# A change to a kernel

A Trainium2 kernel in raw Bass. Each change is traced through the code before it is run; then its result is given, and at the end why.

## The inputs

From the reference program:

~~~python
kernel_name = 'mk_flamingo_gated_d1_seqx_r8_e5e71d'
~~~

The reference program's inputs, by name, type and shape:

~~~text
x: float32 [32, 128, 128]
ctx_2048: float32 [32, 128, 256]
mask_BxS2_fk1: float32 [32, 128]
g_xattn: float32 [1]
g_ffn: float32 [1]
L0_xattn_W_src: float32 [256, 256]
L0_xattn_b_src: float32 [256]
L0_xattn_W_tgt: float32 [128, 128]
L0_xattn_b_tgt: float32 [128]
L0_xattn_W_out: float32 [128, 256]
L0_xattn_b_out: float32 [128]
L0_ffn_router_w: float32 [8, 128]
L0_ffn_w1: float32 [8, 128, 512]
L0_ffn_w2: float32 [8, 512, 128]
~~~

## The kernel

This version passes the check below. Parts that the changes do not touch are left out, as marked.

~~~python
from contextlib import ExitStack
import concourse.bass as bass
from concourse import mybir
F32 = mybir.dt.float32
BF16 = mybir.dt.bfloat16
U32 = mybir.dt.uint32
I32 = mybir.dt.int32
F32R = mybir.dt.float32r
ALU = mybir.AluOpType
ACT = mybir.ActivationFunctionType
AX = mybir.AxisListType
BATCH = 32
T = 128
D = 128
SRC = 256
FCH = SRC // 128
HEADS = 8
HD = D // HEADS
HALF = HEADS // 2
VPAD = 32
EXPERTS = 8
HID = 512
HCH = HID // 128
GROUP = 4
GROUPS = BATCH // GROUP
EPS = 1e-5
SCALE = float(HD) ** -0.5
MASKED = 1e30
LAG_PROJ = 4
LAG_SCORE = 6
LAG_PV = 7
LAG_O = 8
LAG_OUT = 3
LAG_ROUTE = 4
LAG_SEND = 5
STEADY = LAG_SEND
DRAINED = GROUPS + LAG_SEND
ROW = D + 2
# ... lines 39 to 41 left out
RING = 8
XRING = 4
LAG_UP = 2
LAG_HT = 3
LAG_DOWN = 4
SLOTS = -(-(PICKS // 128 + EXPERTS - 1) // RING) * RING
SPARE = SLOTS - PICKS // 128
NOWHERE = 1 << 20
W1_STEPS = range(2 * GROUP, 2 * GROUP + EXPERTS)
# ... lines 51 to 60 left out
def sequence(g, k, lag):
    n = GROUP * g + (k - lag)
    if isinstance(n, int) and not 0 <= n < BATCH:
        return None
    return n
def group(g, lag):
    n = g - lag
    if isinstance(n, int) and not 0 <= n < GROUPS:
        return None
    return n
def outbox(G):
    shared = GROUPS - LAG_ROUTE
    if not isinstance(G, int) or G <= shared:
        return 0, G
    i = (G - shared) % 2
    return i, (G - shared - i) // 2 + (shared if i == 0 else 0)
# ... lines 77 to 89 left out
def wait(eng, sem, value):
    if not isinstance(value, int) or value > 0:
        eng.wait_ge(sem, value)
def gated_cross_attention_moe(nc, x, ctxT, mask, weights, vectors, w1, w2, ident_c, tables_c,
                              integers_c, rows, picked, out):
    with ExitStack() as stack:
# ... lines 96 to 101 left out
        ident = sb("ident", [128, 128])
        tables = sb("tables", [128, HEADS + SLOTS + EXPERTS + 128 + EXPERTS * EXPERTS])
        headmask = tables[:, 0:HEADS]
# ... lines 105 to 111 left out
        strict_b = sb("strict_b", [128, 128], BF16)
        ones_b = sb("ones_b", [128, 128], BF16)
# ... lines 114 to 116 left out
        wsrc = wts[:, 0:FCH * SRC].rearrange("p (c o) -> p c o", c=FCH)
        wtgt = wts[:, FCH * SRC:FCH * SRC + D]
        wout = wts[:, FCH * SRC + D:FCH * SRC + 3 * D]
        router = wts[:, FCH * SRC + 3 * D:FCH * SRC + 3 * D + 128]
        bkey = wts[:, FCH * SRC + 3 * D + 128:FCH * SRC + 3 * D + 129]
# ... lines 122 to 126 left out
        wout_g = sb("wout_g", [128, 2, D])
        bout_g = sb("bout_g", [128, D])
        tgates = sb("tgates", [128, 2])
        w1s = sb("w1s", [128, EXPERTS, HID])
# ... lines 131 to 139 left out
        ctxs = sb("ctxs", [128, GROUP, FCH, T])
        xn = sb("xn", [128, GROUP, D])
        xnT = sb("xnT", [128, 2, T])
        kT = sb("kT", [128, 2, T])
        qT = sb("qT", [128, 2, T])
        kblk = sb("kblk", [128, 2, HEADS, T])
        vals = sb("vals", [128, 4, HEADS, VPAD])
        prob = sb("prob", [128, 2, HEADS, T])
        probT = sb("probT", [128, 2, HEADS, T])
        rowmax = sb("rowmax", [128, 2, HEADS])
        oT = sb("oT", [128, 2, T])
        rsum = sb("rsum", [128, 2, HEADS])
        on = sb("on", [128, GROUP, D])
        onT = sb("onT", [128, GROUP, T])
# ... lines 154 to 163 left out
        rs2 = sb("rs2", [128, GROUP])
        mr2 = sb("mr2", [128, GROUP])
        x2n = sb("x2n", [128, GROUP, D])
# ... lines 167 to 180 left out
        sel_b = sb("sel_b", [128, GROUP, EXPERTS], BF16)
        before = sb("before", [128, EXPERTS], BF16)
        picks = sb("picks", [128, EXPERTS])
# ... lines 184 to 187 left out
        xr = sb("xr", [128, 2, 2, GROUP, ROW])
# ... lines 189 to 202 left out
        w1h = sb("w1h", [128, EXPERTS, HID], F32R)
# ... lines 204 to 213 left out
        ps_score = [bank("ps_score0"), bank("ps_score1")]
        ps_pT = [bank("ps_pT0"), bank("ps_pT1")]
        ps_xT = bank("ps_xT")
        ps_proj = bank("ps_proj")
        ps_o = bank("ps_o")
        ps_tail = bank("ps_tail")
# ... lines 220 to 227 left out
        s_ffnw = sem("s_ffnw")
        s_x = sem("s_x")
        s_ctx = [sem(f"s_ctx{i}") for i in range(GROUP)]
# ... lines 231 to 233 left out
        s_setup = sem("s_setup")
        s_pad0 = sem("s_pad0")
        s_pen = sem("s_pen")
        s_late = sem("s_late")
# ... lines 238 to 245 left out
        s_xnT = sem("s_xnT")
        s_proj = sem("s_proj")
        s_k = sem("s_k")
        s_q = sem("s_q")
        s_v = sem("s_v")
        s_xo = sem("s_xo")
        s_kb = sem("s_kb")
        s_sc = sem("s_sc")
        s_max = sem("s_max")
        s_cen = sem("s_cen")
        s_exp = sem("s_exp")
        s_pT = sem("s_pT")
        s_pTs = sem("s_pTs")
        s_pv = sem("s_pv")
        s_oT = sem("s_oT")
        s_o = sem("s_o")
        s_rsum = sem("s_rsum")
        s_on = sem("s_on")
        s_onTp = sem("s_onTp")
        s_onT = sem("s_onT")
        s_oproj = sem("s_oproj")
# ... lines 267 to 271 left out
        s_mr2 = sem("s_mr2")
        s_x2n = sem("s_x2n")
        s_x2Tp = sem("s_x2Tp")
        s_x2nT = sem("s_x2nT")
        s_xr = sem("s_xr")
        s_lg = sem("s_lg")
        s_rt = sem("s_rt")
        s_lexp = sem("s_lexp")
        s_rank = sem("s_rank")
        s_pos = sem("s_pos")
        s_send = [sem(f"s_send{i}") for i in range(2)]
# ... lines 283 to 285 left out
        s_w1h = sem("s_w1h")
# ... lines 287 to 299 left out
        s_yb = [sem(f"s_yb{i}") for i in range(GROUPS)]
# ... lines 301 to 303 left out
        ROUTE = 23
        SELECTED = 18
        STATS = 2 * GROUP
        POS = 5
        SEND = 16 * 2 * GROUP
# ... lines 309 to 315 left out
        def flat(ap):
            return ap.rearrange("p a b -> p (a b)")
        def heads(ap):
            return ap.rearrange("p (h s) -> p h s", h=HALF)
# ... lines 320 to 323 left out
        def _(sp):
# ... lines 325 to 330 left out
            sp.dma_start(ident[:, :], ident_c).then_inc(s_ident, 16)
            sp.dma_start(wts[:, :], weights).then_inc(s_wts, 16)
            sp.dma_start(vecs[:, :], vectors.broadcast_to([128, 2 * D + 2])).then_inc(s_wts, 16)
            for b in range(2):
                sp.dma_start(ctxs[:, b, :, :], ctxT[:, b, :, :]).then_inc(s_ctx[b], 16)
            sp.dma_start(maskbc[:, 0:GT], mask_v[:, 0:GT].broadcast_to([128, GT])).then_inc(s_mask0, 16)
            sp.dma_start(tables[:, :], tables_c).then_inc(s_tables, 16)
            sp.dma_start(maskrow[:, :], mask_v).then_inc(s_tables, 16)
            for b in range(2, GROUP):
                sp.dma_start(ctxs[:, b, :, :], ctxT[:, b, :, :]).then_inc(s_ctx[b], 16)
            sp.wait_ge(s_x, 16)
            sp.dma_start(xs[:, GROUP:2 * GROUP, :], x_v[:, GROUP:2 * GROUP, :]).then_inc(s_x, 16)
            sp.dma_start(maskbc[:, GT:BATCH * T], mask_v[:, GT:BATCH * T]
                         .broadcast_to([128, BATCH * T - GT])).then_inc(s_mask, 16)
            sp.dma_start(integers[:, :], integers_c).then_inc(s_ints, 16)
            sp.dma_start(w1s[:, :, :], w1.rearrange("e d h -> d e h")).then_inc(s_ffnw, 16)
            def loads(g, next_x):
# ... lines 348 to 351 left out
                for b in range(GROUP):
                    sp.wait_ge(s_proj, GROUP * g + (b - GROUP + 1))
                    sp.dma_start(ctxs[:, b, :, :],
                                 ctxT[:, bass.ds(GROUP * g + b, 1), :, :]
                                 .rearrange("p o c t -> p (o c) t")).then_inc(s_ctx[b], 16)
# ... lines 357 to 359 left out
            for e in range(EXPERTS):
                sp.dma_start(w2s[:, e, :, :], w2[e, :, :].rearrange("(c p) d -> p c d", p=128)
                             ).then_inc(s_ffnw, 16)
            sp.wait_ge(s_pad0, 2)
            sp.dma_start(rows[EXPERTS * REGION:EXPERTS * REGION + 128 * SPARE, :]
                         .rearrange("(i p) c -> p i c", p=128),
                         padrow[:, :].unsqueeze(1).broadcast_to([128, SPARE, ROW])).then_inc(s_pads, 16)
# ... lines 367 to 372 left out
            for i, used in (outbox(GROUPS - 2), outbox(GROUPS - 1)):
                sp.wait_ge(s_send[i], SEND * (used + 1))
            def load(j, r, first):
                at = row_of(slot_row[0:1, j:j + 1] if isinstance(j, int)
# ... lines 377 to 387 left out
            for G in range(GROUPS):
                sp.dma_start(yb[G], picked_v[:, GROUP * G:GROUP * (G + 1), :, :]).then_inc(s_yb[G], 16)
            sp.wait_ge(s_out, 16 * GROUPS)
        @block.gpsimd
        def _(pool):
            nc.gpsimd.memset(minus_half[:, :], -0.5).then_inc(s_zero, 1)
            nc.gpsimd.memset(onesrow[:, :], 0.0).then_inc(s_zero, 1)
            nc.gpsimd.memset(vals[:, :, :, :], 0.0).then_inc(s_zero, 1)
# ... lines 396 to 398 left out
            nc.gpsimd.memset(vals[:, :, :, HD:HD + 1], 1.0).then_inc(s_pool0, 1)
            def step(g, k):
                G = group(g, 0)
                if k == 1 and G is not None:
# ... lines 403 to 408 left out
                    nc.gpsimd.tensor_tensor(mr1[:, :], nm1[:, :], rs1[:, :], ALU.mult).then_inc(s_mr1, 1)
                if isinstance(g, int) and (g, k) == (0, 2):
                    pool.wait_ge(s_tables, 32)
                    nc.gpsimd.tensor_scalar(penalty[0:1, :], maskrow[:, :], -1.0, MASKED,
                                            ALU.add, ALU.mult).then_inc(s_pen, 1)
                G = group(g, LAG_OUT)
                if k == 2 and G is not None:
                    pool.wait_ge(s_ln2, G + 1)
                    wait(pool, s_x2n, GROUP * G)
                    nc.gpsimd.tensor_tensor(rs2[:, :], ve2[:, :], minus_half[:, :],
                                            ALU.pow).then_inc(s_rs2, 1)
# ... lines 420 to 430 stand in the diff
                    for b in range(GROUP):
                        nc.gpsimd.indirect_dma_start(
# ... lines 433 to 447 stand in the diff
                        pool.wait_ge(s_setup, 2)
                    pool.wait_ge(s_xn, GROUP * G + GROUP)
                    nc.gpsimd.tensor_tensor(
                        xs[:, bass.ds(GROUP * G, GROUP), :], xs[:, bass.ds(GROUP * G, GROUP), :],
                        bout_g[:, :].unsqueeze(1).broadcast_to([128, GROUP, D]),
                        ALU.add).then_inc(s_xb, 1)
            bound = pool.to_reg(PICKS - 1)
            carriers = []
            def settled():
                carriers.append(None)
                c = len(carriers) % 32
                return nc.gpsimd.tensor_tensor(pscratch[0:1, c:c + 1], minus_half[0:1, 0:1],
                                               minus_half[0:1, 0:1], ALU.add)
            each_step(pool, step)
            def send(j, r):
# ... lines 463 to 465 left out
                nc.gpsimd.indirect_dma_start(
                    out=picked, out_offset=bass.IndirectOffsetOnAxis(
                        ap=xg[:, r, D + 1:D + 2].bitcast(I32), axis=0),
# ... lines 469 to 476 left out
        def _(act):
            act.wait_ge(s_wts, 32)
            nc.scalar.activation(tgates[:, :], gates, ACT.Tanh).then_inc(s_gate, 1)
            def normalise(G, seqs_of, dst, mr, rs, done):
                for b in seqs_of:
                    nc.scalar.activation(
                        dst[:, b, :], xs[:, bass.ds(GROUP * G + b, 1), :].rearrange("p o d -> p (o d)"),
                        ACT.Identity, bias=mr[:, b:b + 1], scale=rs[:, b:b + 1]).then_inc(done, 1)
            def step(g, k):
                n = sequence(g, k, LAG_PROJ)
                if n is not None:
                    act.wait_ge(s_xT, n + 1)
# ... lines 489 to 494 stand in the diff
                    wait(act, s_oproj, G)
                    nc.scalar.activation(flat(onT[:, :, :]), ps_tail[:, :], ACT.Copy).then_inc(s_onT, 1)
                if k == 3 and G is not None:
                    act.wait_ge(s_x2Tp, G + 1)
# ... lines 499 to 551 stand in the diff
                    wait(act, s_xT, GROUP * (G - 1) + 2)
                    normalise(G, range(2), xn, mr1, rs1, s_xn)
                if k == 3 and G is not None:
                    wait(act, s_xT, GROUP * G)
                    normalise(G, range(2, GROUP), xn, mr1, rs1, s_xn)
            each_step(act, step)
            def work(q, r):
                j = slot_of(q, r, 0)
                if j is not None:
                    act.wait_ge(f_xT, j + 1)
                    wait(act, f_up, j - XRING + 1)
                    nc.scalar.activation(xh[:, r % XRING, :], ps_x[r % 2][:, 0:128],
                                         ACT.Copy).then_inc(f_xh, 1)
                j = slot_of(q, r, LAG_UP)
                if j is not None:
# ... lines 567 to 569 left out
                    nc.scalar.activation(hid[:, i, :, :], heads(ps_score[i][:, :]),
                                         ACT.Gelu).then_inc(f_gelu, 1)
            each_slot(act, work)
            for G in range(GROUPS):
# ... lines 574 to 577 left out
        def _(dve):
# ... lines 579 to 583 left out
            def statistics(G, s, st, mv, ve, nm, done, used):
                wait(dve, used, GROUP * G)
# ... lines 586 to 594 left out
                nc.vector.tensor_scalar(nm[:, :], mv[:, :, 0], -1.0, None, ALU.mult).then_inc(done[0], 1)
                nc.vector.tensor_scalar(ve[:, :], mv[:, :, 1], EPS, None, ALU.add).then_inc(done[1], 1)
            def early_setup():
                dve.wait_ge(s_gate, 1)
                nc.vector.tensor_scalar(flat(wout_g[:, :, :]), wout, tgates[:, 0:1], None,
                                        ALU.mult).then_inc(s_setup, 1)
                nc.vector.tensor_scalar(bout_g[:, :], bout, tgates[:, 0:1], None,
                                        ALU.mult).then_inc(s_setup, 1)
            def late_setup():
                nc.vector.memset(padrow[:, 0:D], 0.0).then_inc(s_pad0, 1)
                nc.vector.memset(before[:, :], 0.0).then_inc(s_late, 1)
                nc.vector.memset(ones_b[:, :], 1.0).then_inc(s_late, 1)
                nc.vector.memset(rsum[:, :, :], 1.0).then_inc(s_late, 1)
                dve.wait_ge(s_tables, 32)
                dve.wait_ge(s_ints, 16)
                nc.vector.tensor_copy(padrow[:, D:ROW].bitcast(I32), padmeta).then_inc(s_pad0, 1)
                nc.vector.tensor_copy(strict_b[:, :], strict).then_inc(s_late, 1)
                nc.vector.tensor_scalar(regions[:, :], iota8, float(REGION), None, ALU.mult).then_inc(s_late, 1)
                dve.wait_ge(s_late, 5)
                settled()
            def routing(G):
                at = [0]
                def then(ins):
                    at[0] += 1
                    ins.then_inc(s_rt, 1)
                def done(count):
                    dve.wait_ge(s_rt, ROUTE * G + count)
                def per_expert(ap):
                    return ap.unsqueeze(2).broadcast_to([128, GROUP, EXPERTS])
                def first():
# ... lines 625 to 628 left out
                    then(nc.vector.tensor_tensor(lcen[:, :, :], logits, per_expert(lmax[:, :]),
                                                 ALU.subtract))
# ... lines 631 to 634 left out
                    then(nc.vector.tensor_reduce(lsum[:, :], lexp[:, :, :], AX.X, ALU.add))
# ... lines 636 to 644 left out
                    then(nc.vector.tensor_tensor(topp[:, :, :], top[:, :, 0:2],
                                                 linv[:, :].unsqueeze(2).broadcast_to([128, GROUP, 2]),
                                                 ALU.mult))
                def second():
                    assert at[0] == 14
                    experts = iota8.unsqueeze(1).broadcast_to([128, GROUP, EXPERTS])
                    done(13)
                    wait(dve, s_pos, POS * G)
# ... lines 653 to 656 left out
                    then(nc.vector.scalar_tensor_tensor(tsum[:, :], topp[:, :, 0], 1e-9, topp[:, :, 1],
                                                        ALU.add, ALU.add))
                    done(16)
                    then(nc.vector.tensor_tensor(sel_b[:, :, :], sel[:, 0, :, :], sel[:, 1, :, :],
                                                 ALU.add))
                    assert at[0] == SELECTED
# ... lines 663 to 665 left out
                    then(nc.vector.tensor_reduce(picks[:, :], sel_b[:, :, :].rearrange("p b e -> p e b"),
                                                 AX.X, ALU.add))
                    done(19)
                    then(nc.vector.tensor_scalar(tw[:, :], tinv[:, :], tgates[:, 1:2], None, ALU.mult))
                    box, used = outbox(G)
                    wait(dve, s_send[box], SEND * used)
                    then(nc.vector.tensor_copy(
                        xr[:, box, :, :, D + 1].bitcast(I32),
                        dest[:, bass.ds(GROUP * G, GROUP), :].rearrange("p b k -> p k b")))
                    done(21)
                    then(nc.vector.tensor_tensor(
                        xr[:, box, :, :, D].rearrange("p k b -> p b k"), topp[:, :, :],
                        tw[:, :].unsqueeze(2).broadcast_to([128, GROUP, 2]), ALU.mult))
# ... lines 679 to 703 stand in the diff
                    at[0] += 1
                    ins.then_inc(s_plan, 1)
                    dve.wait_ge(s_plan, at[0])
                dve.wait_ge(s_total, 1)
                then(nc.vector.tensor_copy(total[:, :], ps_tail[:, 0:EXPERTS]))
                then(nc.vector.tensor_tensor(prow[:, :], total[:, :], regions[:, :], ALU.add))
                then(nc.vector.tensor_copy(pad_row[:, :], prow[:, :]))
                then(nc.vector.tensor_scalar(srow[:, 0:BATCH], iota[:, 0:BATCH], 128.0, None, ALU.mult))
                then(nc.vector.tensor_tensor(
                    more[:, :, :], total[:, :].unsqueeze(2).broadcast_to([128, EXPERTS, BATCH]),
                    srow[:, 0:BATCH].unsqueeze(1).broadcast_to([128, EXPERTS, BATCH]), ALU.is_gt))
                then(nc.vector.tensor_reduce(nslots[:, :], more[:, :, :], AX.X, ALU.add))
                then(nc.vector.tensor_tensor(
                    upto[:, :, :], below,
                    nslots[:, :].unsqueeze(1).broadcast_to([128, EXPERTS, EXPERTS]), ALU.mult))
                then(nc.vector.tensor_reduce(ends[:, :], upto[:, :, :], AX.X, ALU.add))
                then(nc.vector.tensor_tensor(
                    past[:, :, :], iota[:, 0:SLOTS].unsqueeze(2).broadcast_to([128, SLOTS, EXPERTS]),
                    ends[:, :].unsqueeze(1).broadcast_to([128, SLOTS, EXPERTS]), ALU.is_ge))
                then(nc.vector.tensor_tensor(
                    gone[:, :, :], past[:, :, :],
                    nslots[:, :].unsqueeze(1).broadcast_to([128, SLOTS, EXPERTS]), ALU.mult))
                then(nc.vector.tensor_reduce(sexp[:, :], past[:, :, :], AX.X, ALU.add))
                then(nc.vector.tensor_reduce(sgone[:, :], gone[:, :, :], AX.X, ALU.add))
                then(nc.vector.tensor_tensor(srow[:, :], iota[:, 0:SLOTS], sgone[:, :], ALU.subtract))
                then(nc.vector.tensor_scalar(sgone[:, :], srow[:, :], 128.0, None, ALU.mult))
                then(nc.vector.scalar_tensor_tensor(slot_row[:, :], sexp[:, :], float(REGION),
                                                    sgone[:, :], ALU.mult, ALU.add))
                then(nc.vector.tensor_scalar(slot_exp[:, :], sexp[:, :], float(EXPERTS - 1), None,
                                             ALU.min))
# ... lines 734 to 742 stand in the diff
                    wait(dve, s_cen, 2 * (n - 1))
                    for h in range(2):
                        dve.wait_ge(s_sc, 2 * n + (h + 1))
# ... lines 746 to 760 stand in the diff
                    o3 = ps_o[:, 0:2 * T].rearrange("p (h c) -> p h c", c=VPAD)
                    dve.wait_ge(s_o, n + 1)
                    wait(dve, s_on, n - 1)
                    nc.vector.reciprocal(rsum[:, r, :], o3[:, :, HD]).then_inc(s_rsum, 1)
                    dve.wait_ge(s_rsum, n + 1)
                    wait(dve, s_onTp, g - LAG_O // GROUP)
                    nc.vector.tensor_tensor(
# ... lines 768 to 773 stand in the diff
                    cols = bass.ds(n * T, T)
                    if isinstance(n, int) and n in (0, GROUP):
                        dve.wait_ge(s_mask0 if n == 0 else s_mask, 16)
                    dve.wait_ge(s_k, n + 1)
                    wait(dve, s_sc, 2 * (n - 1))
                    nc.vector.scalar_tensor_tensor(qT[:, r, :], ps_proj[:, T:2 * T], bqry,
                                                   maskbc[:, cols], ALU.add, ALU.mult).then_inc(s_q, 1)
                    wait(dve, s_pv, n - 3)
                    nc.vector.tensor_tensor(
                        vals[:, (k - LAG_PROJ) % 4, :, 0:HD],
                        ps_proj[:, 2 * T:3 * T].rearrange("p (h c) -> p h c", c=HD),
                        bval.rearrange("p (h c) -> p h c", c=HD), ALU.add).then_inc(s_v, 1)
# ... lines 786 to 791 stand in the diff
                    statistics(G, s_st1, st1, mv1, ve1, nm1, (s_nm1, s_ln1), s_xn)
                G = group(g, LAG_OUT)
                if k == 1 and G is not None:
                    dve.wait_ge(s_oproj, G + 1)
                    wait(dve, s_xo, GROUP * G + GROUP)
                    x4 = xs[:, bass.ds(GROUP * G, GROUP), :]
                    nc.vector.tensor_tensor(x4, seqs(ps_tail[:, :]), x4, ALU.add).then_inc(s_x2, 1)
                    dve.wait_ge(s_x2, G + 1)
                    statistics(G, s_st2, st2, mv2, ve2, nm2, (s_nm2, s_ln2), s_x2n)
                G = group(g, LAG_ROUTE)
                if k == 2 and G is not None:
                    parts[:] = routing(G)
                    parts[0]()
                if isinstance(g, int) and (g, k) == (0, 1):
                    early_setup()
                if isinstance(g, int) and (g, k) == (1, 0):
                    late_setup()
                if isinstance(g, int) and GROUP * g + k in W1_STEPS:
                    e = GROUP * g + k - W1_STEPS[0]
                    dve.wait_ge(s_w1h, e + 1)
                    nc.vector.tensor_tensor(w1l[:, e, :], w1s[:, e, :], w1h[:, e, :].bitcast(F32),
                                            ALU.subtract).then_inc(s_w1l, 1)
            each_step(dve, step)
            plan()
            def work(q, r):
                j = slot_of(q, r, 0)
                if j is not None:
                    dve.wait_ge(f_xh, j + 1)
                    wait(dve, f_up, j - XRING + 1)
                    nc.vector.tensor_tensor(xl[:, r % XRING, :], ps_x[r % 2][:, 0:128],
                                            xh[:, r % XRING, :].bitcast(F32),
                                            ALU.subtract).then_inc(f_xl, 1)
                j = slot_of(q, r, LAG_HT)
                if j is not None:
# ... lines 826 to 828 left out
                    nc.vector.tensor_copy(hidT[:, i, :, :], heads(ps_pT[i][:, :])).then_inc(f_hTs, 1)
                j = slot_of(q, r, LAG_DOWN)
                if j is not None:
# ... lines 832 to 834 left out
                    nc.vector.tensor_scalar(yo[:, i, :], ps_y[i % 2][:, 0:D], xg[:, i, D:D + 1], None,
                                            ALU.mult).then_inc(f_y, 1)
            each_slot(dve, work)
            for G in range(GROUPS):
                x4 = xs[:, GROUP * G:GROUP * (G + 1), :]
                dve.wait_ge(s_yb[G], 16)
                nc.vector.tensor_tensor(x4, x4, yb[G][:, :, 0, :], ALU.add).then_inc(s_y1, 1)
                dve.wait_ge(s_y1, G + 1)
                nc.vector.tensor_tensor(x4, x4, yb[G][:, :, 1, :], ALU.add).then_inc(s_y2, 1)
        @block.tensor
        def _(pe):
            pe.wait_ge(s_ident, 16)
            def step(g, k):
                n = sequence(g, k, LAG_PROJ)
                if n is not None:
                    pe.wait_ge(s_xn, n + 1)
# ... lines 851 to 863 stand in the diff
                    if isinstance(n, int) and n == 0:
                        pe.wait_ge(s_pen, 1)
                    pe.wait_ge(s_q, n + 1)
                    pe.wait_ge(s_kb, n + 1)
                    for h in range(2):
                        wait(pe, s_cen, 2 * n + (h - 1))
                        nc.tensor.matmul(ps_score[h][:, :], qT[:, r, :],
                                         flat(kblk[:, r, HALF * h:HALF * (h + 1), :]),
                                         start=True, stop=False)
                        nc.tensor.matmul(ps_score[h][:, :], onesrow[:, :],
# ... lines 874 to 879 stand in the diff
                    wait(pe, s_x2, min(G + 2, GROUPS) if isinstance(G, int) else G + 2)
                    wait(pe, s_pos, POS * (G - 1) + 1)
                    for b in range(GROUP):
                        last = nc.tensor.matmul(ps_tail[:, b * 128:(b + 1) * 128], x2nT[:, b, :],
                                                router, start=True, stop=True)
                    last.then_inc(s_lg, 1)
                G = group(g, LAG_OUT)
                if k == 3 and G is not None:
                    pe.wait_ge(s_x2n, GROUP * G + GROUP)
                    wait(pe, s_rt, ROUTE * (G - 1) + 2)
                    for b in range(GROUP):
                        last = nc.tensor.transpose(ps_tail[:, b * T:(b + 1) * T], x2n[:, b, :], ident[:, :])
                    last.then_inc(s_x2Tp, 1)
                G = group(g, LAG_OUT)
                if k == 0 and G is not None:
                    pe.wait_ge(s_on, GROUP * G + GROUP)
                    wait(pe, s_x2nT, G)
                    wait(pe, s_pos, POS * (G - 2) + 1)
# ... lines 898 to 937 stand in the diff
                    pe.wait_ge(s_pTs, 2 * n + 2)
                    pe.wait_ge(s_v, n + 1)
                    wait(pe, s_on, n)
                    for h in range(HEADS):
                        q = h % HALF
                        last = nc.tensor.matmul(
# ... lines 944 to 966 stand in the diff
                             stop=True).then_inc(s_total, 1)
            pe.wait_ge(s_ffnw, 16 * (1 + EXPERTS))
            pe.wait_ge(s_w1l, EXPERTS)
            pe.wait_ge(s_plan, PLAN)
            def experts_of(first, count):
                at = (slot_exp[0:1, first:first + count] if isinstance(first, int)
                      else slot_exp[0:1, bass.ds(first, count)])
                _, values = nc.values_load_multi_w_load_instructions(
                    at, engines=[mybir.EngineType.PE], min_val=0, max_val=EXPERTS - 1,
                    skip_runtime_bounds_check_because="the plan takes the minimum with the last expert")
                return [bass.ds(v, 1) for v in values]
            turn = {}
            def work(q, r):
                if r == 0:
                    first = RING * q - LAG_DOWN if not isinstance(q, int) or q > 0 else 0
                    last = SLOTS if isinstance(q, int) and q == SLOTS // RING else RING * q + RING - LAG_UP
                    count = RING - LAG_UP + LAG_DOWN if not isinstance(q, int) else last - first
                    turn["experts"] = experts_of(first, count)
                    turn["first"] = 0 if isinstance(q, int) and q == 0 else -LAG_DOWN
# ... lines 986 to 988 left out
                if j is not None:
                    pe.wait_ge(f_load[r], 2 * (j - r) + 16)
                    wait(pe, f_xl, j - 1)
                    nc.tensor.transpose(ps_x[r % 2][:, 0:128], xg[:, r, 0:D], ident[:, :]).then_inc(f_xT, 1)
                j = slot_of(q, r, LAG_UP)
                if j is not None:
# ... lines 995 to 998 left out
                    for a, w, first in ((xh, w1h, True), (xl, w1h, False), (xh, w1l, False)):
                        last = nc.tensor.matmul(ps_score[i][:, :], a[:, (r - LAG_UP) % XRING, :],
                                                w[:, e, :].rearrange("p o h -> p (o h)"),
                                                start=first, stop=(w is w1l))
                    last.then_inc(f_up, 1)
                j = slot_of(q, r, LAG_HT)
                if j is not None:
# ... lines 1006 to 1008 left out
                    for c in range(HCH):
                        last = nc.tensor.transpose(ps_pT[i][:, c * 128:(c + 1) * 128], hid[:, i, c, :],
                                                   ident[:, :])
                    last.then_inc(f_hT, 1)
                j = slot_of(q, r, LAG_DOWN)
                if j is not None:
# ... lines 1015 to 1018 left out
                    for c in range(HCH):
                        last = nc.tensor.matmul(ps_y[i][:, 0:D], hidT[:, i, c, :],
                                                w2s[:, e, c, :].rearrange("p o d -> p (o d)"),
                                                start=(c == 0), stop=(c == HCH - 1))
                    last.then_inc(f_down, 1)
# ... lines 1024 to 1063 left out
~~~

## The check

Each version is built for the chip and then run in the instruction-level simulator with its race detector on. The run must end, and the outputs must be finite and agree with the reference within bounds. A version can fail by a data race, a semaphore race, a deadlock, NaN or inf, wrong values, a read of memory that it has not written, or a refusal by the build. The simulator fills memory that was never written with NaN and refuses most reads of bytes that still belong to an earlier tile.

## Change 1, to the kernel above

~~~diff
--- before.py
+++ after.py
@@ -420,11 +420,20 @@
                     pool.wait_ge(s_rs2, G + 1)
                     pool.wait_ge(s_nm2, G + 1)
                     nc.gpsimd.tensor_tensor(mr2[:, :], nm2[:, :], rs2[:, :], ALU.mult).then_inc(s_mr2, 1)
+                n = sequence(g, k, LAG_PROJ)
+                if n is not None:
+                    r = (k - LAG_PROJ) % 2
+                    pool.wait_ge(s_k, n + 1)
+                    wait(pool, s_sc, 2 * (n - 1))
+                    nc.gpsimd.tensor_tensor(
+                        kblk[:, r, :, :], kT[:, r, :].unsqueeze(1).broadcast_to([128, HEADS, T]),
+                        headmask.unsqueeze(2).broadcast_to([128, HEADS, T]),
+                        ALU.mult).then_inc(s_kb, 1)
                 G = group(g, LAG_SEND)
                 pick = {1: 0, 3: 1}.get(k) if isinstance(G, int) and G == GROUPS - 3 else k
                 if pick in (0, 1) and G is not None:
                     i = outbox(G)[0]
-                    pool.wait_ge(s_pos, POS * G + 4)
+                    pool.wait_ge(s_pos, POS * G + POS)
                     pool.wait_ge(s_rt, ROUTE * G + ROUTE)
                     pool.wait_ge(s_xr, 2 * G + 2)
                     settled()
@@ -433,15 +442,6 @@
                             out=rows, out_offset=bass.IndirectOffsetOnAxis(
                                 ap=posi[:, i, pick, b:b + 1], axis=0),
                             in_=xr[:, i, pick, b, :], in_offset=None).then_inc(s_send[i], 16)
-                n = sequence(g, k, LAG_PROJ)
-                if n is not None:
-                    r = (k - LAG_PROJ) % 2
-                    pool.wait_ge(s_k, n + 1)
-                    wait(pool, s_sc, 2 * (n - 1))
-                    nc.gpsimd.tensor_tensor(
-                        kblk[:, r, :, :], kT[:, r, :].unsqueeze(1).broadcast_to([128, HEADS, T]),
-                        headmask.unsqueeze(2).broadcast_to([128, HEADS, T]),
-                        ALU.mult).then_inc(s_kb, 1)
                 G = group(g, 0)
                 if k == 3 and G is not None:
                     if isinstance(g, int) and g == 0:
@@ -489,6 +489,40 @@
                     wait(act, s_proj, n - 1)
                     nc.scalar.activation(xnT[:, (k - LAG_PROJ) % 2, :], ps_xT[:, 0:T],
                                          ACT.Copy).then_inc(s_xnT, 1)
+                G = group(g, LAG_ROUTE)
+                if k == 3 and G is not None:
+                    box, used = outbox(G)
+                    wait(act, s_send[box], SEND * used)
+                    for i in range(2):
+                        nc.scalar.activation(xr[:, box, i, :, 0:D], x2n[:, :, :],
+                                             ACT.Copy).then_inc(s_xr, 1)
+                G = group(g, LAG_OUT)
+                if k == 3 and G is not None:
+                    act.wait_ge(s_mr2, G + 1)
+                    wait(act, s_x2Tp, G)
+                    wait(act, s_xr, 2 * G)
+                    normalise(G, range(GROUP), x2n, mr2, rs2, s_x2n)
+                n = sequence(g, k, LAG_PV)
+                if n is not None:
+                    r = (k - LAG_PV) % 2
+                    wait(act, s_pv, n - 1)
+                    for h in range(2):
+                        act.wait_ge(s_pT, 2 * n + (h + 1))
+                        nc.scalar.activation(flat(probT[:, r, HALF * h:HALF * (h + 1), :]),
+                                             ps_pT[h][:, :], ACT.Copy).then_inc(s_pTs, 1)
+                n = sequence(g, k, LAG_SCORE)
+                if n is not None:
+                    r = (k - LAG_SCORE) % 2
+                    for h in range(2):
+                        act.wait_ge(s_cen, 2 * n + (h + 1))
+                        p = flat(prob[:, r, HALF * h:HALF * (h + 1), :])
+                        nc.scalar.activation(p, p, ACT.Exp, scale=SCALE).then_inc(s_exp, 1)
+                n = sequence(g, k, LAG_PROJ)
+                if n is not None:
+                    act.wait_ge(s_proj, n + 1)
+                    wait(act, s_kb, n - 1)
+                    nc.scalar.activation(kT[:, (k - LAG_PROJ) % 2, :], ps_proj[:, 0:T], ACT.Identity,
+                                         bias=bkey).then_inc(s_k, 1)
                 G = group(g, LAG_OUT)
                 if k == 0 and G is not None:
                     act.wait_ge(s_onTp, G + 1)
@@ -499,53 +533,20 @@
                     wait(act, s_lg, G)
                     nc.scalar.activation(flat(x2nT[:, :, :]), ps_tail[:, :],
                                          ACT.Copy).then_inc(s_x2nT, 1)
+                if isinstance(g, int) and GROUP * g + k in W1_STEPS:
+                    e = GROUP * g + k - W1_STEPS[0]
+                    act.wait_ge(s_ffnw, 16)
+                    nc.scalar.activation(w1h[:, e, :], w1s[:, e, :], ACT.Copy).then_inc(s_w1h, 1)
                 n = sequence(g, k, LAG_PV)
                 if n is not None:
-                    r = (k - LAG_PV) % 2
-                    wait(act, s_pv, n - 1)
-                    for h in range(2):
-                        act.wait_ge(s_pT, 2 * n + (h + 1))
-                        nc.scalar.activation(flat(probT[:, r, HALF * h:HALF * (h + 1), :]),
-                                             ps_pT[h][:, :], ACT.Copy).then_inc(s_pTs, 1)
-                n = sequence(g, k, LAG_SCORE)
-                if n is not None:
-                    r = (k - LAG_SCORE) % 2
-                    for h in range(2):
-                        act.wait_ge(s_cen, 2 * n + (h + 1))
-                        p = flat(prob[:, r, HALF * h:HALF * (h + 1), :])
-                        nc.scalar.activation(p, p, ACT.Exp, scale=SCALE).then_inc(s_exp, 1)
-                n = sequence(g, k, LAG_PROJ)
-                if n is not None:
-                    act.wait_ge(s_proj, n + 1)
-                    wait(act, s_kb, n - 1)
-                    nc.scalar.activation(kT[:, (k - LAG_PROJ) % 2, :], ps_proj[:, 0:T], ACT.Identity,
-                                         bias=bkey).then_inc(s_k, 1)
+                    act.wait_ge(s_pv, n + 1)
+                    wait(act, s_o, n)
+                    nc.scalar.activation(flat(oT[:, :, :]), ps_o[:, 0:2 * T], ACT.Copy).then_inc(s_oT, 1)
                 G = group(g, LAG_ROUTE)
-                if k == 2 and G is not None:
-                    box, used = outbox(G)
-                    wait(act, s_send[box], SEND * used)
-                    for i in range(2):
-                        nc.scalar.activation(xr[:, box, i, :, 0:D], x2n[:, :, :],
-                                             ACT.Copy).then_inc(s_xr, 1)
                 if k == 2 and G is not None:
                     act.wait_ge(s_rt, ROUTE * G + 2)
                     nc.scalar.activation(flat(lexp[:, :, :]), flat(lcen[:, :, :]),
                                          ACT.Exp).then_inc(s_lexp, 1)
-                if isinstance(g, int) and GROUP * g + k in W1_STEPS:
-                    e = GROUP * g + k - W1_STEPS[0]
-                    act.wait_ge(s_ffnw, 16)
-                    nc.scalar.activation(w1h[:, e, :], w1s[:, e, :], ACT.Copy).then_inc(s_w1h, 1)
-                G = group(g, LAG_OUT)
-                if k == 2 and G is not None:
-                    act.wait_ge(s_mr2, G + 1)
-                    wait(act, s_x2Tp, G)
-                    wait(act, s_xr, 2 * G)
-                    normalise(G, range(GROUP), x2n, mr2, rs2, s_x2n)
-                n = sequence(g, k, LAG_PV)
-                if n is not None:
-                    act.wait_ge(s_pv, n + 1)
-                    wait(act, s_o, n)
-                    nc.scalar.activation(flat(oT[:, :, :]), ps_o[:, 0:2 * T], ACT.Copy).then_inc(s_oT, 1)
                 G = group(g, 0)
                 if k == 2 and G is not None:
                     act.wait_ge(s_mr1, G + 1)
@@ -679,25 +680,25 @@
                     done(ROUTE)
                     assert at[0] == ROUTE
                 return first, second
-            def position(G):
+            def place_picks(G):
                 dve.wait_ge(s_rank, G + 1)
-                box, used = outbox(G)
-                wait(dve, s_send[box], SEND * used)
                 nc.vector.tensor_tensor(
                     place[:, :, :], ps_tail[:, 0:GROUP * EXPERTS].rearrange("p (b e) -> p b e", b=GROUP),
                     regions[:, :].unsqueeze(1).broadcast_to([128, GROUP, EXPERTS]),
                     ALU.add).then_inc(s_pos, 1)
+            def position(G):
                 dve.wait_ge(s_pos, POS * G + 1)
                 nc.vector.tensor_tensor(
                     placed[:, :, :, :], sel[:, :, :, :],
                     place[:, :, :].unsqueeze(1).broadcast_to([128, 2, GROUP, EXPERTS]),
                     ALU.mult).then_inc(s_pos, 1)
+                nc.vector.tensor_tensor(before[:, :], before[:, :], picks[:, :], ALU.add).then_inc(s_pos, 1)
                 dve.wait_ge(s_pos, POS * G + 2)
                 nc.vector.tensor_reduce(pos[:, :, :], placed[:, :, :, :], AX.X, ALU.add).then_inc(s_pos, 1)
-                dve.wait_ge(s_pos, POS * G + 3)
+                box, used = outbox(G)
+                wait(dve, s_send[box], SEND * used)
+                dve.wait_ge(s_pos, POS * G + 4)
                 nc.vector.tensor_copy(posi[:, box, :, :], pos[:, :, :]).then_inc(s_pos, 1)
-                nc.vector.tensor_tensor(before[:, :], before[:, :], picks[:, :], ALU.add).then_inc(s_pos, 1)
-                dve.wait_ge(s_pos, POS * G + POS)
             def plan():
                 at = [0]
                 def then(ins):
@@ -734,9 +735,6 @@
                 assert at[0] == PLAN
             parts = []
             def step(g, k):
-                G = group(g, LAG_SEND)
-                if k == 0 and G is not None:
-                    position(G)
                 n = sequence(g, k, LAG_SCORE)
                 if n is not None:
                     r = (k - LAG_SCORE) % 2
@@ -746,15 +744,6 @@
                         nc.vector.tensor_reduce(rowmax[:, r, HALF * h:HALF * (h + 1)],
                                                 heads(ps_score[h][:, :]), AX.X, ALU.max
                                                 ).then_inc(s_max, 1)
-                    wait(dve, s_pT, 2 * (n - 1))
-                    for h in range(2):
-                        dve.wait_ge(s_max, 2 * n + (h + 1))
-                        nc.vector.tensor_tensor(
-                            prob[:, r, HALF * h:HALF * (h + 1), :], heads(ps_score[h][:, :]),
-                            rowmax[:, r, HALF * h:HALF * (h + 1)].unsqueeze(2)
-                            .broadcast_to([128, HALF, T]), ALU.subtract).then_inc(s_cen, 1)
-                if k == 3 and group(g, LAG_ROUTE) is not None:
-                    parts[1]()
                 n = sequence(g, k, LAG_O)
                 if n is not None:
                     r = (k - LAG_O) % 2
@@ -768,6 +757,21 @@
                         on[:, (k - LAG_O) % GROUP, :].rearrange("p (h c) -> p h c", c=HD),
                         o3[:, :, 0:HD], rsum[:, r, :].unsqueeze(2).broadcast_to([128, HEADS, HD]),
                         ALU.mult).then_inc(s_on, 1)
+                n = sequence(g, k, LAG_SCORE)
+                if n is not None:
+                    r = (k - LAG_SCORE) % 2
+                    wait(dve, s_pT, 2 * (n - 1))
+                    for h in range(2):
+                        dve.wait_ge(s_max, 2 * n + (h + 1))
+                        nc.vector.tensor_tensor(
+                            prob[:, r, HALF * h:HALF * (h + 1), :], heads(ps_score[h][:, :]),
+                            rowmax[:, r, HALF * h:HALF * (h + 1)].unsqueeze(2)
+                            .broadcast_to([128, HALF, T]), ALU.subtract).then_inc(s_cen, 1)
+                if k == 3 and group(g, LAG_ROUTE) is not None:
+                    parts[1]()
+                G = group(g, LAG_SEND)
+                if k == 0 and G is not None:
+                    place_picks(G)
                 n = sequence(g, k, LAG_PROJ)
                 if n is not None:
                     r = (k - LAG_PROJ) % 2
@@ -786,6 +790,9 @@
                     dve.wait_ge(s_xb, g)
                     x1 = xs[:, bass.ds(n, 1), :].rearrange("p o d -> p (o d)")
                     nc.vector.tensor_tensor(x1, ps_proj[:, 3 * T:4 * T], x1, ALU.add).then_inc(s_xo, 1)
+                G = group(g, LAG_SEND)
+                if k == 0 and G is not None:
+                    position(G)
                 G = group(g, 0)
                 if k == 0 and G is not None:
                     dve.wait_ge(s_x, 16 * (G + 1))
@@ -851,13 +858,6 @@
                     wait(pe, s_xnT, n)
                     nc.tensor.transpose(ps_xT[:, 0:T], xn[:, (k - LAG_PROJ) % GROUP, :],
                                         ident[:, :]).then_inc(s_xT, 1)
-                G = group(g, LAG_OUT)
-                if k == 1 and G is not None:
-                    pe.wait_ge(s_onT, G + 1)
-                    for b in range(GROUP):
-                        last = nc.tensor.matmul(ps_tail[:, b * D:(b + 1) * D], onT[:, b, :],
-                                                wout_g[:, 1, :], start=True, stop=True)
-                    last.then_inc(s_oproj, 1)
                 n = sequence(g, k, LAG_SCORE)
                 if n is not None:
                     r = (k - LAG_SCORE) % 2
@@ -874,6 +874,64 @@
                                          penalty[:, bass.ds(n * T, T)].unsqueeze(1)
                                          .broadcast_to([128, HALF, T]),
                                          start=False, stop=True).then_inc(s_sc, 1)
+                G = group(g, LAG_SEND)
+                if k == 0 and G is not None:
+                    pe.wait_ge(s_rt, ROUTE * G + SELECTED)
+                    if isinstance(G, int) and G == 0:
+                        pe.wait_ge(s_late, 5)
+                    pe.wait_ge(s_x2nT, min(G + 2, GROUPS) if isinstance(G, int) else G + 2)
+                    nc.tensor.matmul(ps_tail[:, 0:GROUP * EXPERTS], strict_b[:, :], flat(sel_b[:, :, :]),
+                                     start=True, stop=False)
+                    for b in range(GROUP - 1):
+                        left = GROUP - 1 - b
+                        nc.tensor.matmul(
+                            ps_tail[:, EXPERTS * (b + 1):EXPERTS * GROUP], ones_b[:, :],
+                            sel_b[:, b, :].unsqueeze(1).broadcast_to([128, left, EXPERTS]),
+                            start=False, stop=False)
+                    nc.tensor.matmul(ps_tail[:, 0:GROUP * EXPERTS], ones_b[:, :],
+                                     before[:, :].unsqueeze(1).broadcast_to([128, GROUP, EXPERTS]),
+                                     start=False, stop=True).then_inc(s_rank, 1)
+                G = group(g, LAG_OUT)
+                if k == 1 and G is not None:
+                    pe.wait_ge(s_onT, G + 1)
+                    for b in range(GROUP):
+                        last = nc.tensor.matmul(ps_tail[:, b * D:(b + 1) * D], onT[:, b, :],
+                                                wout_g[:, 1, :], start=True, stop=True)
+                    last.then_inc(s_oproj, 1)
+                n = sequence(g, k, LAG_O)
+                if n is not None:
+                    pe.wait_ge(s_oT, n + 1)
+                    for h in range(2):
+                        last = nc.tensor.transpose(ps_o[:, h * T:(h + 1) * T], oT[:, h, :], ident[:, :])
+                    last.then_inc(s_o, 1)
+                n = sequence(g, k, LAG_PV)
+                if n is not None:
+                    r = (k - LAG_PV) % 2
+                    for h in range(2):
+                        pe.wait_ge(s_exp, 2 * n + (h + 1))
+                        wait(pe, s_pTs, 2 * n + (h - 1))
+                        for j in range(HALF):
+                            last = nc.tensor.transpose(ps_pT[h][:, j * T:(j + 1) * T],
+                                                       prob[:, r, HALF * h + j, :], ident[:, :])
+                        last.then_inc(s_pT, 1)
+                n = sequence(g, k, LAG_PROJ)
+                if n is not None:
+                    r = (k - LAG_PROJ) % 2
+                    b = (k - LAG_PROJ) % GROUP
+                    pe.wait_ge(s_xnT, n + 1)
+                    pe.wait_ge(s_ctx[b], 16 * g)
+                    wait(pe, s_xo, n)
+                    if isinstance(n, int) and n == 0:
+                        pe.wait_ge(s_setup, 1)
+                    for c in range(FCH):
+                        nc.tensor.matmul(ps_proj[:, 0:T], wsrc[:, c, 0:D], ctxs[:, b, c, :],
+                                         start=(c == 0), stop=(c == FCH - 1))
+                    nc.tensor.matmul(ps_proj[:, T:2 * T], wtgt, xnT[:, r, :], start=True, stop=True)
+                    for c in range(FCH):
+                        nc.tensor.matmul(ps_proj[:, 2 * T:3 * T], ctxs[:, b, c, :], wsrc[:, c, D:2 * D],
+                                         start=(c == 0), stop=(c == FCH - 1))
+                    nc.tensor.matmul(ps_proj[:, 3 * T:4 * T], xnT[:, r, :], wout_g[:, 0, :],
+                                     start=True, stop=True).then_inc(s_proj, 1)
                 G = group(g, LAG_ROUTE)
                 if k == 2 and G is not None:
                     pe.wait_ge(s_x2nT, G + 1)
@@ -898,40 +956,6 @@
                     for b in range(GROUP):
                         last = nc.tensor.transpose(ps_tail[:, b * T:(b + 1) * T], on[:, b, :], ident[:, :])
                     last.then_inc(s_onTp, 1)
-                n = sequence(g, k, LAG_O)
-                if n is not None:
-                    pe.wait_ge(s_oT, n + 1)
-                    for h in range(2):
-                        last = nc.tensor.transpose(ps_o[:, h * T:(h + 1) * T], oT[:, h, :], ident[:, :])
-                    last.then_inc(s_o, 1)
-                n = sequence(g, k, LAG_PV)
-                if n is not None:
-                    r = (k - LAG_PV) % 2
-                    for h in range(2):
-                        pe.wait_ge(s_exp, 2 * n + (h + 1))
-                        wait(pe, s_pTs, 2 * n + (h - 1))
-                        for j in range(HALF):
-                            last = nc.tensor.transpose(ps_pT[h][:, j * T:(j + 1) * T],
-                                                       prob[:, r, HALF * h + j, :], ident[:, :])
-                        last.then_inc(s_pT, 1)
-                n = sequence(g, k, LAG_PROJ)
-                if n is not None:
-                    r = (k - LAG_PROJ) % 2
-                    b = (k - LAG_PROJ) % GROUP
-                    pe.wait_ge(s_xnT, n + 1)
-                    pe.wait_ge(s_ctx[b], 16 * g)
-                    wait(pe, s_xo, n)
-                    if isinstance(n, int) and n == 0:
-                        pe.wait_ge(s_setup, 1)
-                    for c in range(FCH):
-                        nc.tensor.matmul(ps_proj[:, 0:T], wsrc[:, c, 0:D], ctxs[:, b, c, :],
-                                         start=(c == 0), stop=(c == FCH - 1))
-                    nc.tensor.matmul(ps_proj[:, T:2 * T], wtgt, xnT[:, r, :], start=True, stop=True)
-                    for c in range(FCH):
-                        nc.tensor.matmul(ps_proj[:, 2 * T:3 * T], ctxs[:, b, c, :], wsrc[:, c, D:2 * D],
-                                         start=(c == 0), stop=(c == FCH - 1))
-                    nc.tensor.matmul(ps_proj[:, 3 * T:4 * T], xnT[:, r, :], wout_g[:, 0, :],
-                                     start=True, stop=True).then_inc(s_proj, 1)
                 n = sequence(g, k, LAG_PV)
                 if n is not None:
                     r = (k - LAG_PV) % 2
@@ -944,23 +968,6 @@
                             ps_o[VPAD * q:VPAD * (q + 1), (h // HALF) * T:(h // HALF + 1) * T],
                             vals[:, (k - LAG_PV) % 4, h, :], probT[:, r, h, :], start=True, stop=True)
                     last.then_inc(s_pv, 1)
-                G = group(g, LAG_ROUTE)
-                if k == 3 and G is not None:
-                    pe.wait_ge(s_rt, ROUTE * G + SELECTED)
-                    if isinstance(G, int) and G == 0:
-                        pe.wait_ge(s_late, 5)
-                    pe.wait_ge(s_x2nT, min(G + 2, GROUPS) if isinstance(G, int) else G + 2)
-                    nc.tensor.matmul(ps_tail[:, 0:GROUP * EXPERTS], strict_b[:, :], flat(sel_b[:, :, :]),
-                                     start=True, stop=False)
-                    for b in range(GROUP - 1):
-                        left = GROUP - 1 - b
-                        nc.tensor.matmul(
-                            ps_tail[:, EXPERTS * (b + 1):EXPERTS * GROUP], ones_b[:, :],
-                            sel_b[:, b, :].unsqueeze(1).broadcast_to([128, left, EXPERTS]),
-                            start=False, stop=False)
-                    nc.tensor.matmul(ps_tail[:, 0:GROUP * EXPERTS], ones_b[:, :],
-                                     before[:, :].unsqueeze(1).broadcast_to([128, GROUP, EXPERTS]),
-                                     start=False, stop=True).then_inc(s_rank, 1)
             each_step(pe, step)
             pe.wait_ge(s_pos, POS * GROUPS)
             nc.tensor.matmul(ps_tail[:, 0:EXPERTS], ones_b[:, :], before[:, :], start=True,
~~~

### Trace

1. The hunks, in order.
- Pool: the `kblk` block (`s_kb`, `kT`, `headmask`) moves ahead of the sends. The send wait goes from `POS * G + 4` to `POS * G + POS`.
- ACT: `xr` (`s_xr`) and the `x2n` normalise move from k == 2 to k == 3, near the top. `probT`, `prob` and `kT` move ahead of `onT` and `x2nT`. `w1h` and `oT` precede `lexp`.
- DVE: `position` is split into `place_picks` (`place`, reads `ps_tail`, first `s_pos`) and `position` (`placed`, `before`, `pos`, `posi`). The send-box wait moves before `posi`. The final `s_pos` wait goes.
- DVE step: the k == 0 call leaves the top. The order is now row maxima, LAG_O block, `prob` subtraction, `parts[1]`, `place_picks`, LAG_PROJ block, `position`.
- PE: rank matmuls move from LAG_ROUTE k == 3 to LAG_SEND k == 0, after scores. `oproj` follows them. O, PV transposes and projection move ahead of `lg`, `x2Tp` and `onTp`.

2. Pool sends. At LAG_SEND the first send waits `s_pos` 5G+5. The increments are now place 1, placed 2, before 3, pos 4, posi 5, so `posi` is the fifth and the new value matches it. `kblk` now comes before this wait. DVE's `position` runs after its LAG_PROJ block, which needs `s_k`, `s_sc`, `s_pv` and `s_xb`, none of which depends on the send. The new Pool order closes.

3. DVE counts inside `position`. `placed` waits 5G+1. `before` is issued behind `placed`, and both increment `s_pos`. The Trainium skill gives the VectorE queue as strict FIFO, so 5G+2 is met by `placed` and 5G+4 by `pos`. `before` overwrites what the rank matmul reads, but `place_picks` has waited `s_rank` G+1. Could `posi(G-1)` still be reading `pos`? `parts[1]` for G holds `wait(dve, s_pos, POS * G)` and runs at the k == 3 before, so that closes as well.

4. ACT at k == 3. With g = 5, `xr` handles G = 1 and reads `x2n` written at (4,3). Between the two, the (4,3) `x2nT` block waits `s_x2Tp` 2, and PE's `x2Tp` waits `s_x2n` 8. `normalise` for G = 2 then waits `s_xr` 4, met by the two copies just issued for G = 1. It also needs `s_mr2` 3, from Pool at (5,2). PE's `x2Tp` at (5,3) needs `s_x2n` 12, from ACT at the same step, and ACT needs only the earlier `s_xT` before it. No cycle arises here.

5. Rank without the `s_late` wait. G = 0 now falls at g = 5, which is STEADY, so g may be a loop value and `isinstance(G, int) and G == 0` may be false. Are `strict_b`, `ones_b` and `before` ordered then? PE waits `s_rt` 18, raised by DVE after its own `dve.wait_ge(s_late, 5)` at (1,0). This closes through DVE.

6. `ps_tail` hand-over on PE. At (5,0) the order is rank(0), then `onTp(2)`. Rank(0) waits `s_rt` 18 (from (4,3)) and `s_x2nT` 2 (x2Tp(1) evacuated, also (4,3)). Both are available, so rank(0) can run and raise `s_rank` to 1. Then `onTp(2)` waits:
- `pe.wait_ge(s_on, GROUP * G + GROUP)` = 12, where `on` for n = 11 is made at (4,3);
- `wait(pe, s_x2nT, G)` = 2;
- `wait(pe, s_pos, POS * (G - 2) + 1)` = 5·0+1 = 1.
The value 1 comes only from `place_picks(0)`, since nothing else increments `s_pos` before it.

7. Does DVE reach `place_picks(0)` at (5,0) without `onTp(2)`? DVE's order at (5,0) is as follows.
- Row maxima for n = 14 need `s_sc` 29 and 30. PE's score for n = 14 comes before rank, so this passes.
- LAG_O, n = 20-8 = 12: `s_o` 13 comes from PE's O transposes, which stand before `onTp`, so this passes too. `rsum` is written.
- Then `wait(dve, s_onTp, g - LAG_O // GROUP)` = 5-2 = 3.
`s_onTp` rises once per `onTp`: onTp(0) at (3,0), onTp(1) at (4,0), onTp(2) at (5,0). Before onTp(2) it stands at 2. DVE therefore stops at this wait, and `place_picks(0)` stands behind it, after the `prob` subtraction.

8. Could that wait be satisfied or skipped otherwise? The value 3 is positive, or a loop expression, and `wait` emits it in either case. It protects slot `(k - LAG_O) % GROUP` = 0 of `on`, which onTp(2) reads as sequence 8, so the two really are linked. PE's queue carries `onTp(2)` behind its `s_pos` wait. PE holds there for `s_pos` 1, and DVE holds for `s_onTp` 3. Each waits for an instruction queued behind the other's wait.

9. The old order at the same point: `position(0)` stood first in DVE's step and needed only `s_rank` and `s_send`. Rank(0) was issued at (4,3), so `s_pos` reached 1 before DVE asked for `s_onTp` 3. The old order had no cycle; putting the LAG_O block ahead of `place_picks` makes one.

10. Earlier steps, for any failure met first. At (3,0) onTp(0) has `s_pos` value 5·(-2)+1, so no wait is emitted, and at (4,0) the value is -4, again none. DVE waits `s_onTp` 1 at (3,0) and 2 at (4,0), and both are met. For the moved blocks:
- PE's projection at step t waits `s_xnT`, which ACT issues first in t;
- the PV transposes wait `s_exp` from t-1;
- O waits `s_oT` from t-1;
- PV waits `s_pTs`, which ACT issues after `xnT` and, at k == 3, after `x2n`.
ACT's `kT` waits `s_proj` n+1, ahead of `onT`, and PE issues the projection before `onTp`. ACT's `oT` waits `s_pv`; at k == 0 PE's PV follows `onTp`, and ACT's `onT`, which precedes `oT`, needs only `onTp`. All of these pass up to (5,0).

11. Weighing. The reordered memory accesses examined stay ordered, and the new `s_pos` numbers agree with their users. The cycle at g = 5, k = 0 (PE: `s_pos` ≥ 1 before onTp(2); DVE: `s_onTp` ≥ 3 before place_picks(0)) depends only on queue order and fixed counts, so it occurs on every schedule. The forecast is a hang at the first group that has both a rank and an `onTp`, before any output is written.

Verdict before the run: it deadlocks (chance of passing: 3 in 100).

### Result

The version deadlocked.

~~~text
DeadlockException: Deadlock detected!
simulate(): machine quiescent with 15 timeline(s) still parked — deadlock:
  Core 0: PE waits for DVE, DVE waits for PE.
  The program has branches, so an instruction said to be still to come may never run.
  Core 0: PE is stuck at I-4116 (Matmult, kernel.py:957): s_pos (Sem162) is 0 and must be >= 1. DVE I-2334 (TensorTensor, kernel.py:685) would add 1, but comes 5 instructions after I-2325, where DVE is stuck; 29 more instructions would add to it.
  Core 0: DVE is stuck at I-2325 (TensorTensor, kernel.py:756): s_onTp (Sem145) is 2 and must be >= 3. PE I-4119 (Matmult, kernel.py:957) would add 1, but comes 3 instructions after I-4116, where PE is stuck; 3 more instructions would add to it.
  Core 0: ACT is stuck at I-1295 (Activation, kernel.py:519): s_cen (Sem136) is 28 and must be >= 29. DVE 
~~~

## Trying a fix

Steps 6 and 7 found this: PE is parked at onTp(2) with s_pos 0 of 1, DVE at the LAG_O multiply with s_onTp 2 of 3. place_picks(0) must precede that s_onTp wait; rank stays where the change put it. The ACT line is cut.

~~~diff
--- before.py
+++ after.py
@@ -745,4 +745,7 @@
                                                 heads(ps_score[h][:, :]), AX.X, ALU.max
                                                 ).then_inc(s_max, 1)
+                G = group(g, LAG_SEND)
+                if k == 0 and G is not None:
+                    place_picks(G)
                 n = sequence(g, k, LAG_O)
                 if n is not None:
@@ -770,7 +773,4 @@
                 if k == 3 and group(g, LAG_ROUTE) is not None:
                     parts[1]()
-                G = group(g, LAG_SEND)
-                if k == 0 and G is not None:
-                    place_picks(G)
                 n = sequence(g, k, LAG_PROJ)
                 if n is not None:
~~~

Rank(0) follows only the input transpose and the scores on PE, so DVE can run place_picks(0) after its row maxima and free onTp(2), which lifts s_onTp to 3. The order of s_pos increments is unchanged, and place is still guarded by the wait on POS * G in parts[1]. The remaining risk is a second fault in ACT or Pool order that the early stop hid, perhaps in a left-out line. Chance of passing: 87 in 100.

The patched version passed the check.

The run confirms that the cycle is gone and that no second fault stood behind it in this check; it was not run on a chip. The patch cures the fault by moving the call alone, with no wait or count changed. It gives up the change's order in part: at k == 0 the LAG_O block and the `prob` subtraction now stand behind `s_rank`. The call need only precede the `s_onTp` wait; other places before that wait were not tried.

## Why change 1 failed

In the kernel before the change both waits stood, but `position(G)` opened DVE's step and rank was issued one step earlier.

The deciding rule comes from the code: each engine waits for an increment queued behind the other's wait. A chip would hang too (not run): the waits are real, and the Trainium skill's hang page names an unsatisfiable set of semaphore waits as a cause.

The trace in hindsight. Steps 6 and 7 decided it. Step 4 is false in "ACT needs only the earlier `s_xT` before it". At (5,3) ACT also passes `wait(act, s_send[box], SEND * used)`; `outbox(1)` gives box 0, used 1, so 128 is required from Pool's sends of group 0, besides the `s_mr2` 3 that the step itself names. Step 10 is false in saying that ACT's `onT` "needs only `onTp`": its block also holds `wait(act, s_oproj, G)`. PE issues that `oproj` at k == 1 of the group step before, so the order still closes. The first run stopped at (5,0) and did not reach the `s_send` wait. The patched version ran to its end, so both waits are met there, and the memory orderings of steps 3 to 5 passed the race detector in that version.

To carry over. When blocks are reordered on several in-order engines, take each wait, whatever it guards (here one guards a PSUM bank and the other an SBUF slot), and check that the instruction supplying its increment is not queued, on the other engine, behind a wait that depends, directly or through further engines, on something later on this one. Begin at the first step where both blocks are active.
